# A change to a kernel

A Trainium2 kernel in raw Bass. Each change is traced through the code before it is run; then its result is given, and at the end why.

## The inputs

From the reference program:

~~~python
kernel_name = 'mk_sandwich_d1_jaxref_r4_7fc7d1'
_drawn_inputs = setup_inputs
def setup_inputs(seed: int=0):
    np.random.seed(seed)
    _w = jnp.asarray
    def _L0_attn_setup():
        import jax, jax.numpy as jnp
        import numpy as np
        B, S, D = (2, 512, 256)
        H = 16
        HD = D // H
        SCALE = HD ** (-0.5)
        key = jax.random.key(seed)
        ks = jax.random.split(key, 9)
        init = lambda k, shape: jax.random.normal(k, shape, dtype=jnp.float32) * (1.0 / np.sqrt(shape[-1]))
        return {'x': jax.random.normal(ks[0], (B, S, D), dtype=jnp.float32), 'wq': init(ks[1], (D, D)), 'bq': jnp.zeros((D,), jnp.float32), 'wk': init(ks[2], (D, D)), 'bk': jnp.zeros((D,), jnp.float32), 'wv': init(ks[3], (D, D)), 'bv': jnp.zeros((D,), jnp.float32), 'wo': init(ks[4], (D, D)), 'bo': jnp.zeros((D,), jnp.float32)}
    _L0_attn_in = _L0_attn_setup()
    def _L0_ffn_setup():
        import jax, jax.numpy as jnp
        import numpy as np
        TOP_K = 2
        key = jax.random.key(seed)
        ks = jax.random.split(key, 6)
        B, S, D, E = (8, 1024, 256, 8)
        s = 1.0 / np.sqrt(D)
        return {'x': jax.random.normal(ks[0], (B, S, D), dtype=jnp.float32), 'Wr': jax.random.normal(ks[1], (D, E), dtype=jnp.float32) * s, 'br': jnp.zeros((E,), dtype=jnp.float32), 'W1': jax.random.normal(ks[2], (E, D, D), dtype=jnp.float32) * s, 'b1': jnp.zeros((E, D), dtype=jnp.float32), 'W2': jax.random.normal(ks[3], (E, D, D), dtype=jnp.float32) * s, 'b2': jnp.zeros((E, D), dtype=jnp.float32)}
    _L0_ffn_in = _L0_ffn_setup()
    _d = {'L0_attn_x': _L0_attn_in['x'], 'L0_attn_wq': _L0_attn_in['wq'], 'L0_attn_bq': _L0_attn_in['bq'], 'L0_attn_wk': _L0_attn_in['wk'], 'L0_attn_bk': _L0_attn_in['bk'], 'L0_attn_wv': _L0_attn_in['wv'], 'L0_attn_bv': _L0_attn_in['bv'], 'L0_attn_wo': _L0_attn_in['wo'], 'L0_attn_bo': _L0_attn_in['bo'], 'L0_ffn_Wr': _L0_ffn_in['Wr'], 'L0_ffn_br': _L0_ffn_in['br'], 'L0_ffn_W1': _L0_ffn_in['W1'], 'L0_ffn_b1': _L0_ffn_in['b1'], 'L0_ffn_W2': _L0_ffn_in['W2'], 'L0_ffn_b2': _L0_ffn_in['b2']}
    _x0 = _d['L0_attn_x']
    _d['L0_attn_x'] = jax.random.normal(jax.random.fold_in(jax.random.key(seed), 1), (4, 2048, 256), dtype=_x0.dtype)
    del _x0
    return _d
def setup_inputs(seed=0):
    import zlib
    import numpy as np
    out = dict(_drawn_inputs(seed))
    spreads = {'L0_attn_bq': (0.0, 0.1),
     'L0_attn_bk': (0.0, 0.1),
     'L0_attn_bv': (0.0, 0.1),
     'L0_attn_bo': (0.0, 0.1),
     'L0_ffn_br': (0.0, 0.1),
     'L0_ffn_b1': (0.0, 0.1),
     'L0_ffn_b2': (0.0, 0.1)}
    factors = {}
    for name, (base, spread) in spreads.items():
        noise = np.random.default_rng([zlib.crc32(name.encode()), seed]).standard_normal(out[name].shape)
        drawn = base * np.exp(spread * noise) if base else spread * noise
        out[name] = jnp.asarray(drawn.astype(out[name].dtype))
    for name, factor in factors.items():
        out[name] = (out[name] * factor).astype(out[name].dtype)
    return out
~~~

## The kernel

This version passes the check below. Parts that the changes do not touch are left out, as marked.

~~~python
from contextlib import ExitStack
import concourse.bass as bass
from concourse import mybir
F32 = mybir.dt.float32
BF16 = mybir.dt.bfloat16
I32 = mybir.dt.int32
ALU = mybir.AluOpType
ACT = mybir.ActivationFunctionType
AX = mybir.AxisListType
P = 128
B, S, D = 4, 2048, 256
H, HD = 16, 16
E = 8
KD = D // P
CH = 512
TT = CH // P
NC = S // CH
NT = S // P
# ... lines 19 to 24 stand in the diff
SETS = [[(0, 0), (0, 1), (1, 0), (1, 1)], [(0, 2), (2, 0)]]
HALF = P // 2
KA = HD * len(SETS[0])
KB = HD * len(SETS[1])
HP = HG // 2
class Chain:
    def __init__(self, eng, sem, base):
        self.eng, self.sem, self.base, self.n = eng, sem, base, 0
    def mark(self, ins):
        self.n += 1
        ins.then_inc(self.sem, 1)
    def wait(self):
        self.eng.wait_ge(self.sem, self.base + self.n)
LN_MARKS = 4
class LayerNorm:
    def __init__(self, nc, sb, name):
        self.nc = nc
        self.stats = sb(name + "_stats", [P, TT, 6], F32)
        self.tmp = sb(name + "_tmp", [P, 4, TT], F32)
        self.mean = sb(name + "_mean", [P, TT], F32)
        self.var = sb(name + "_var", [P, TT], F32)
        self.std = sb(name + "_std", [P, TT], F32)
        self.rstd = sb(name + "_rstd", [P, TT], F32)
# ... lines 48 to 73 left out
class Constants:
    IDENT, EPS_SET, BUILT = 2, 3, 9 + E
    LOADS = 4
    def __init__(self, nc, ctx):
        def sb(name, shape, dt):
            return ctx.enter_context(nc.sbuf_tensor(name, shape, dt))
        self.nc = nc
        self.ident = sb("ident", [P, P], F32)
        self.query_of = sb("query_of", [P, P], BF16)
        self.later = sb("later", [P, P], BF16)
        self.eps = sb("eps", [P, 1], F32)
        self.place = sb("place", [1, E], F32)
        self.wo = sb("wo", [P, KD, D], F32)
        self.bo = sb("bo", [P, D], F32)
        self.wr = sb("wr", [P, KD, E], F32)
        self.br = sb("br", [1, E], F32)
        self.set = ctx.enter_context(nc.semaphore("const_set"))
        self.loaded = ctx.enter_context(nc.semaphore("const_loaded"))
# ... lines 92 to 98 left out
    def build_rest(self, pool):
# ... lines 100 to 102 left out
        at = 5
        for step, (to, op, first, fill) in enumerate(((self.query_of, ALU.not_equal, 0, 2.0 ** 70),
                                                      (self.query_of, ALU.not_equal, 1, 1.0))):
            for h in range(2):
                half = to[h * HALF:(h + 1) * HALF, :]
                ins = self.nc.gpsimd.affine_select(out=half, in_=half, compare_op=op, fill=fill, base=first,
                                                   pattern=[[-1, P]], channel_multiplier=2)
            ins.then_inc(self.set, 1)
            at += 1
            pool.wait_ge(self.set, at)
        for to_fill, op, fill in ((1, ALU.not_equal, -2.0 ** -30), (1, ALU.is_ge, -2.0 ** 40)):
            for h in range(2):
                half = self.later[h * HALF:(h + 1) * HALF, :]
                ins = self.nc.gpsimd.affine_select(out=half, in_=half, compare_op=op, fill=fill, base=to_fill,
                                                   pattern=[[-1, P]], channel_multiplier=2)
            ins.then_inc(self.set, 1)
            at += 1
            pool.wait_ge(self.set, at)
        for e in range(E):
            pool.wait_ge(self.set, at + e)
            self.nc.gpsimd.memset(self.place[:, e:e + 1], float(e - E)).then_inc(self.set, 1)
    def load(self, sp, ins):
        sp.dma_start(self.wo[:, :], ins["wo"].rearrange("(k p) n -> p k n", p=P)).then_inc(self.loaded, 16)
        sp.dma_start(self.wr[:, :], ins["wr"].rearrange("(k p) n -> p k n", p=P)).then_inc(self.loaded, 16)
        sp.dma_start(self.bo[:, :], ins["bo"].partition_broadcast(P)).then_inc(self.loaded, 16)
        sp.dma_start(self.br[:, :], ins["br"].unsqueeze(0)).then_inc(self.loaded, 16)
class Chunks:
    def __init__(self, nc, ctx, ins, o_scr, inv_scr):
        def sb(name, shape):
            return ctx.enter_context(nc.sbuf_tensor(name, shape, F32))
        def sem(name):
            return ctx.enter_context(nc.semaphore(name))
        self.nc, self.o_scr, self.inv_scr = nc, o_scr, inv_scr
        self.x_t = ins["x"].rearrange("b (c t p) d -> (b c) p t d", p=P, t=TT)
        self.outT = sb("b_outT", [P, 2, CH])
        self.out_stored = [sem(f"b_out_stored{p}") for p in range(2)]
        self.x_sb = sb("c_x", [P, 2, TT, D])
        self.cc = sb("c_cc", [P, NC, KD, CH])
        self.inv = sb("c_inv", [P, NC, KD, CH])
        self.pair_sums = sb("b_pair_sums", [P, 2 * HG * S // P])
        self.sums_ld = sem("b_sums_ld")
        self.sums_inv = sem("b_sums_inv")
        self.inv_stored = sem("b_inv_stored")
        self.x_ld = [sem(f"c_x_ld{p}") for p in range(2)]
        self.first_ld = sem("c_first_ld")
        self.cc_ld = [sem(f"c_cc_ld{c}") for c in range(NC)]
    def load_x(self, eng, n, p):
        eng.dma_start(self.x_sb[:, p], self.x_t[bass.ds(n, 1)].rearrange("a p t d -> p (a t) d")
                      ).then_inc(self.x_ld[p], 16)
    def load_sums(self, sp, q):
# ... lines 153 to 156 left out
        sp.dma_start(self.pair_sums[:, :], self.o_scr[bass.ds(q * 2 * HG, 2 * HG), HD:HD + 1, :]
                     .rearrange("h o (a n) -> h (o a) n", n=2 * HG * S // P)).then_inc(self.sums_ld, 16)
# ... lines 159 to 161 left out
    def store_inverses(self, sp, q):
        sp.wait_ge(self.sums_inv, q + 1)
        sp.dma_start(self.inv_scr[bass.ds(q * 2 * HG, 2 * HG), :]
                     .rearrange("h (a n) -> (h a) n", n=2 * HG * S // P), self.pair_sums[:, :]
                     ).then_inc(self.inv_stored, 16)
    def load_ctx(self, eng, b, c, done):
        for k in range(KD):
            heads = bass.ds(b * H + k * 2 * HG, 2 * HG)
            eng.dma_start(self.cc[:, c, k], self.o_scr[heads, 0:HD, c * CH:(c + 1) * CH]).then_inc(done, 16)
            eng.dma_start(self.inv[:, c, k], self.inv_scr[heads, c * CH:(c + 1) * CH].unsqueeze(1)
                          .to_broadcast([2 * HG, HD, CH])).then_inc(done, 16)
    LOADS = 4
    def load_first(self, eng):
        for c in range(NC):
            self.load_ctx(eng, 0, c, self.first_ld)
            if c < 2:
                self.load_x(eng, c, c)
class Groups:
    LOADS = 2 * 2 * sum(map(len, SETS)) + 2
# ... lines 181 to 194 stand in the diff
    def load_part(self, sp, at, g, part):
        per_side = 2 * sum(map(len, SETS))
        if part < 2 * per_side:
            t, rest = divmod(part, per_side)
            p, n = divmod(rest, per_side // 2)
            i, s = (0, n) if n < len(SETS[0]) else (1, n - len(SETS[0]))
            row = p * HALF + s * HD
            sp.dma_start((self.qT, self.kT)[t][row:row + HD, g, :, i],
                         self.qk_scr[t, SETS[i][s][t], bass.ds(at * HG * HD, HG * HD), :]
# ... lines 204 to 219 stand in the diff
        bqs = sb("a_bqs", [P, KD], F32)
        bvb = sb("a_bv", [P, D], F32)
        x_sb = sb("a_x", [P, 2, TT, D], F32)
# ... lines 223 to 233 stand in the diff
        v_set = sem("a_v_set")
        b_scaled = sem("a_b_scaled")
        chain_s = sem("a_chain")
        var_done = sem("a_var_done")
# ... lines 238 to 256 stand in the diff
            for b in range(B):
                body(b, b == B - 1)
        @block.sync
        def _(sp):
            sp.dma_start(x_sb[:, 0], x_t[0]).then_inc(x_ld[0], 16)
            for i, name in enumerate(("wq", "wk", "wv")):
                sp.dma_start(w[:, i], ins[name].rearrange("(k p) n -> p k n", p=P)).then_inc(w_ld, 16)
            with nc.allow_non_contiguous_dma(reason="512 words of bias"):
                for i, name in enumerate(("bq", "bk")):
                    sp.dma_start(bqk[:, i], ins[name].rearrange("(k p) -> p k", p=P)).then_inc(w_ld, 16)
# ... lines 267 to 276 stand in the diff
                    p = c % 2
                    if not (last and c >= NC - 3):
                        sp.wait_ge(xn_done, n + 2)
                        load_x(n + 3, 1 - p)
                    if last and c == NC - 1:
                        sp.wait_ge(last_v, 1)
                        store_v(b, c)
                    for i, (lo, hi) in enumerate(portions(last, c)):
                        sp.wait_ge(chunk_done, n + 1 + 1 + i)
                        for at in range(lo, hi):
                            t, m = divmod(at, KD)
                            sp.dma_start(qk_scr[t, :, bass.ds(b * D + m * P, P), c * CH:(c + 1) * CH]
                                         .rearrange("s p n -> p s n"), parts[:, p, at]).then_inc(stored[p], 16)
                    if not (last and c == NC - 1):
                        store_v(b, c)
                    if last and c == 0:
                        for q in range(2):
                            sp.wait_ge(stored[q], 16 + 16 * STORES * NC // 2)
                        groups.load(sp, 0, 0)
            def load_x(n, p):
                sp.dma_start(x_sb[:, p], x_t[bass.ds(n, 1)].rearrange("a p t d -> p (a t) d")).then_inc(x_ld[p], 16)
            consts.load(sp, ins)
# ... lines 299 to 316 stand in the diff
            def variance(b, c):
                chain = Chain(v, chain_s, (b * NC + c) * LN_MARKS)
                v.wait_ge(x_ld[c % 2], (b * 2 + c // 2 + 1) * 16)
                ln.variance(chain, x_sb[:, c % 2], var_done)
                return chain
            def normalise(chain, b, c):
                v.wait_ge(std_done, b * NC + c + 1)
                ln.normalise(chain, x_sb[:, c % 2], xn[:, c % 2]).then_inc(xn_done, 1)
            def add_v(n, p):
# ... lines 326 to 332 stand in the diff
                return ins_
            def body(b, last):
                for c in range(NC):
                    n = b * NC + c
                    p = c % 2
                    after = (b, c + 2) if c + 2 < NC else None if last else (b + 1, c + 2 - NC)
# ... lines 339 to 341 left out
                    if last and c == NC - 1:
                        v.wait_ge(stored[p], 16 + (b * 2 + c // 2) * 16 * STORES)
                        add_v(n, p).then_inc(last_v, 1)
                    for i, (lo, hi) in enumerate(portions(last, c)):
                        v.wait_ge(hi_done, n + 1 + i)
                        nc.vector.tensor_tensor(rest[:, lo:hi], full[:, lo:hi], parts[:, p, lo:hi, 0],
# ... lines 348 to 350 left out
                    for i, (lo, hi) in enumerate(portions(last, c)):
                        v.wait_ge(mid_done, n + 1 + i)
                        low = nc.vector.tensor_tensor(parts[:, p, lo:hi, 2], rest[:, lo:hi], parts[:, p, lo:hi, 1],
                                                      ALU.subtract)
                        if last and c == NC - 1:
                            low.then_inc(chunk_done, 1)
                    if not (last and c == NC - 1):
# ... lines 358 to 364 stand in the diff
        @block.scalar
        def _(act):
            def root(b, c):
                act.wait_ge(var_done, b * NC + c + 1)
                ln.root(consts.eps, std_done)
            def copy_xT(b, c):
                act.wait_ge(turned, b * NC + c + 1)
                nc.scalar.copy(xT[:, c % 2], psT[:, :, :]).then_inc(xT_done, 1)
            def body(b, last):
                for c in range(NC):
# ... lines 375 to 377 left out
                    for i in range(2 * KD):
                        act.wait_ge(qk_done, n * 2 * KD + i + 1)
                        t, m = divmod(i, KD)
                        nc.scalar.activation(full[:, i], psQK[:, i], ACT.Identity,
                                             bias=bqs[:, m:m + 1] if t == 0 else bqk[:, 1, m:m + 1],
                                             scale=SCALE if t == 0 else 1.0).then_inc(full_s, 1)
                    if after:
                        copy_xT(*after)
                    act.wait_ge(stored[p], 16 + (b * 2 + c // 2) * 16 * STORES)
                    for lo, hi in portions(last, c):
                        act.wait_ge(full_s, n * 2 * KD + hi)
                        nc.scalar.copy(parts[:, p, lo:hi, 0], full[:, lo:hi]).then_inc(hi_done, 1)
# ... lines 390 to 393 left out
                    for i, (lo, hi) in enumerate(portions(last, c)):
                        act.wait_ge(rest_done, n + 1 + i)
                        nc.scalar.copy(parts[:, p, lo:hi, 1], rest[:, lo:hi]).then_inc(mid_done, 1)
            act.wait_ge(consts.set, consts.EPS_SET)
            for p in range(2):
                act.sem_inc(stored[p], 16)
# ... lines 400 to 404 left out
        @block.tensor
        def _(pe):
            def turn(b, c):
                pe.wait_ge(xn_done, b * NC + c + 1)
                for k in range(KD):
                    for t in range(TT):
                        ins_ = nc.tensor.transpose(psT[:, k, t * P:(t + 1) * P], xn[:, c % 2, t, k * P:(k + 1) * P],
                                                   ident[:, :])
                ins_.then_inc(turned, 1)
            def body(b, last):
                for c in range(NC):
                    n = b * NC + c
                    p = c % 2
                    pe.wait_ge(xT_done, n + 1)
                    for i in range(2 * KD):
                        t, m = divmod(i, KD)
                        for k in range(KD):
                            ins_ = nc.tensor.matmul(psQK[:, i], w[:, t, k, m * P:(m + 1) * P], xT[:, p, k],
                                                    start=(k == 0), stop=(k == KD - 1))
                        ins_.then_inc(qk_done, 1)
# ... lines 425 to 429 left out
                    for t in range(TT):
                        for k in range(KD):
                            ins_ = nc.tensor.matmul(psV[:, t], xT[:, p, k, t * P:(t + 1) * P], w[:, 2, k],
                                                    start=(k == 0), stop=(k == KD - 1))
                    ins_.then_inc(v_done, 1)
            pe.wait_ge(consts.set, consts.IDENT)
# ... lines 436 to 441 left out
KEY_STEPS = [(g, c, kt) for g in range(2) for c in range(NC) for kt in range(TT * (c + 1))]
# ... lines 443 to 445 left out
NPAIR = B * NG // 2
# ... lines 447 to 449 left out
def units(c, qt, pc):
# ... lines 451 to 454 left out
    return [(h,) for h in range(HG)]
# ... lines 456 to 474 left out
def width(c, qt, pc):
    return min(CH, (TT * c + qt + 1) * P - pc * CH)
# ... lines 477 to 480 left out
def step_cost(j):
    cols = [0, 0]
    for i, s in enumerate((j, j - PV_LAG)):
        if 0 <= s < BK:
            _, c, kt = KEY_STEPS[s]
            cols[i] = CH - max(0, kt - TT * c) * P
# ... lines 487 to 489 left out
def pair_jobs(done, until, even=None):
    jobs = [MAX_JOBS[i % len(MAX_JOBS)] for i in range(done, until)]
    jobs = [(x[0], x[1] + i // len(MAX_JOBS), *x[2:]) for i, x in enumerate(jobs, done)]
# ... lines 493 to 523 left out
               for j, slots in enumerate(steps) for slot in slots for job in slot if job[0] == "turn_max")
LEAD = next(n for n in range(len(MAX_JOBS)) if in_time(pair_jobs(n, n + len(MAX_JOBS))))
N_LEAD = sum(x[1] == 0 for x in MAX_JOBS[:LEAD])
BODY_JOBS = pair_jobs(LEAD, LEAD + len(MAX_JOBS))
FIRST = next(n for n in range(LEAD + 1) if in_time(pair_jobs(n, LEAD + len(MAX_JOBS), BODY_JOBS)))
FIRST_JOBS = pair_jobs(FIRST, LEAD + len(MAX_JOBS), BODY_JOBS)
LEAD_JOBS = [x for x in MAX_JOBS[:FIRST] if x[1] == 0]
# ... lines 531 to 550 stand in the diff
        psO = pb("b_psO", [P, CH], F32)
        nm_ld = [[sem(f"b_nm{p}{c}") for c in range(NC)] for p in range(2)]
        ring_full = sem("b_ring_full")
        ring_free = sem("b_ring_free")
        nm_done = sem("b_nm_done")
        scored = sem("b_scored")
        exp_done = sem("b_exp_done")
        stood = sem("b_stood")
        masked = sem("b_masked")
# ... lines 560 to 566 stand in the diff
                body(it, BODY_JOBS, False)
            body(NPAIR - 1, LAST_JOBS, True)
        def chunk_index(it, g, c):
            return it * CHUNKS + g * NC + c
        @block.sync
        def _(sp):
            def place_max(q, g, c, r):
                sp.wait_ge(ring_free, r + 1)
                for h in range(HG):
                    row = h % 2 * HALF + KB
                    sp.dma_start(qT[row:row + 1, g % 2, h // 2, 1, c * CH:(c + 1) * CH]
                                 .rearrange("o (q n) -> o q n", n=P),
                                 nmT[h * TT:(h + 1) * TT, c % 2, :]).then_inc(nm_ld[g % 2][c], 16)
            def store_out(it, g, c):
                sp.wait_ge(out_copied, chunk_index(it, g, c) + 1 + 1)
                sp.dma_start(chunks.o_scr[bass.ds(it * 2 * HG + g * HG, HG), :, c * CH:(c + 1) * CH]
                             .rearrange("h e n -> (h e) n"), outT[:, c % 2]).then_inc(out_stored[c % 2], 16)
            def load_slice(it, j, at, g, n):
                per_step = Groups.LOADS // LOAD_STEPS
                sp.wait_ge(scored, 2 * (it * BK + j))
                for part in range(n * per_step, (n + 1) * per_step):
                    groups.load_part(sp, at, g, part)
            def body(it, steps, last):
                i = len(LEAD_JOBS) if steps is FIRST_JOBS else N_LEAD
                for j, slots in enumerate(steps):
# ... lines 592 to 595 left out
                    if j == SUMS_AT and steps is not FIRST_JOBS:
                        chunks.load_sums(sp, it - 1)
                    if j == INVERT_AT + 4 and steps is not FIRST_JOBS:
                        chunks.store_inverses(sp, it - 1)
                    if j > PV_LAG and ends_chunk(j - PV_LAG - 1):
                        store_out(it, *KEY_STEPS[j - PV_LAG - 1][:2])
                    if j == BK - 8 and last:
                        sp.wait_ge(chunks.inv_stored, 16 * (NPAIR - 1))
                        chunks.load_first(sp)
                    if it > 0 and j == LOAD_AT:
                        sp.wait_ge(pv_done, it * BK + PBUF)
                    if not last and j == GK + PV_LAG + 1:
                        sp.wait_ge(pv_done, it * BK + GK + PBUF)
# ... lines 609 to 614 stand in the diff
            for r, job in enumerate(LEAD_JOBS):
                if job[0] == "turn_max":
                    place_max(*job[1:], r)
            pairs(sp, body)
        @block.gpsimd
        def _(pool):
            def body(it, steps, last):
                for j, (g, c, kt) in enumerate(KEY_STEPS):
                    i = kt - TT * c
                    if i >= 0:
# ... lines 625 to 627 left out
                        nc.gpsimd.affine_select(out=tile, in_=tile, compare_op=ALU.is_ge, fill=0.0, base=0,
                                                pattern=[[0, HG], [1, P]], channel_multiplier=-1
                                                ).then_inc(masked, 1)
            pairs(pool, body)
        @block.vector
        def _(v):
            def do(job, r, bank, it):
                if job[0] == "max":
# ... lines 636 to 639 left out
                    nc.vector.tensor_reduce(
                        pmax[:, c % 2].rearrange("p (h t) n -> p h t n", t=TT)[:, heads[0]:heads[-1] + 1:2, qt, pc],
                        ring[:, bank, 0:k * w].rearrange("p (k w) -> p k w", k=k), AX.X, ALU.max).then_inc(ring_free, 1)
                    if ends:
                        v.wait_ge(ring_free, r + 1)
                        nc.vector.tensor_reduce(nmax[:, c % 2], pmax[:, c % 2, :, 0:c + 1], AX.X, ALU.max,
                                                negate=True).then_inc(nm_done, 1)
                else:
# ... lines 648 to 650 left out
                    count = (it + q + (0 if c < 2 and g == 0 else 1)) * 16 * HG
                    if not (isinstance(count, int) and count == 0):
                        v.wait_ge(nm_ld[bg][bc], count)
                    nc.vector.tensor_copy(nmT[:, c % 2], ring[0:HG * TT, bank, 0:P]).then_inc(ring_free, 1)
            def body(it, steps, last):
                i = len(LEAD_JOBS) if steps is FIRST_JOBS else N_LEAD
                for j, slots in enumerate(steps):
                    if j == INVERT_AT and steps is not FIRST_JOBS:
                        chunks.invert_sums(v, it - 1)
# ... lines 660 to 665 left out
        @block.scalar
        def _(act):
            def body(it, steps, last):
                for j in range(BK + PV_LAG):
                    if j < BK:
                        g, c, kt = KEY_STEPS[j]
                        off = max(0, kt - TT * c) * P
                        act.wait_ge(pv_done, it * BK + j + 1 - PBUF + PBUF)
                        for s in range(2):
                            act.wait_ge(scored, it * 2 * BK + 2 * j + s + 1)
                            nc.scalar.activation(prob[:, j % PBUF, 2 * s:2 * s + 2, off:CH],
                                                 psS[:, 2 * s:2 * s + 2, off:CH], ACT.Exp).then_inc(exp_done, 1)
                    s = j - PV_LAG
                    if s >= 0 and ends_chunk(s):
                        g, c, _ = KEY_STEPS[s]
                        act.wait_ge(pv_done, it * BK + s + 1 + PBUF)
                        before = it * CHUNKS // 2 + g * NC // 2 + c // 2
                        if not (isinstance(before, int) and before == 0):
                            act.wait_ge(out_stored[c % 2], before * 16)
# ... lines 685 to 690 stand in the diff
            def do(job, r, bank, it):
                if not (isinstance(r, int) and r < BANKS):
                    pe.wait_ge(ring_free, r + 1 - BANKS)
                if job[0] == "max":
                    _, q, g, c, qt, pc, heads, ends = job
                    t = TT * c + qt
                    w = width(c, qt, pc)
                    if c == qt == pc == heads[0] == 0:
                        pe.wait_ge(loaded[g], (it + q + 1) * 16 * LOADS)
                    half = heads[0] % 2 * HALF
                    own = slice(half, half + KA)
                    for i, h in enumerate(heads):
# ... lines 703 to 706 left out
                        ins_ = nc.tensor.matmul(ring[:, bank, i * w:(i + 1) * w],
                                                qT[own, g, h // 2, 0, t * P:(t + 1) * P],
                                                kT[own, g, h // 2, 0, pc * CH:pc * CH + w],
                                                start=pc < c, stop=True, skip_group_check=pc == c)
                    ins_.then_inc(ring_full, 1)
                    return heads[0] % 2
                else:
                    _, q, g, c = job
                    pe.wait_ge(nm_done, chunk_index(it + q, g, c) + 1)
                    nc.tensor.transpose(ring[0:HG * TT, bank, 0:P], nmax[:, c % 2], ident[:, :]
                                        ).then_inc(ring_full, 1)
                    return 1
            def body(it, steps, last):
                i = len(LEAD_JOBS) if steps is FIRST_JOBS else N_LEAD
                behind = 1
                for j, slots in enumerate(steps):
                    for s in range(SLOTS_OF_STEP):
                        if s < 2 and j < BK:
                            g, c, kt = KEY_STEPS[j]
                            off = max(0, kt - TT * c) * P
                            if kt == 0 and s == 0:
                                pe.wait_ge(nm_ld[g][c], (it + 1) * 16 * HG)
                            pe.wait_ge(exp_done, it * 2 * BK + 2 * j + s - 1 + 2)
                            for ab, rows in enumerate((KA, KB + 1)):
                                for p in (1 - behind, behind):
                                    own = slice(p * HALF, p * HALF + rows)
                                    ins_ = nc.tensor.matmul(psS[:, 2 * s + p, off:CH],
                                                            kT[own, g, s, ab, kt * P:(kt + 1) * P],
                                                            qT[own, g, s, ab, c * CH + off:(c + 1) * CH],
                                                            start=ab == 0, stop=ab == 1)
                            ins_.then_inc(scored, 1)
                        jj = j - PV_LAG
                        if s == 2 and 0 <= jj < BK:
                            g, c, kt = KEY_STEPS[jj]
                            off = max(0, kt - TT * c) * P
                            if kt >= TT * c:
                                diag = sum(1 for (_, c2, k2) in KEY_STEPS[:jj + 1] if k2 >= TT * c2)
                                pe.wait_ge(masked, it * (2 * NT) + diag)
                            else:
                                pe.wait_ge(exp_done, it * 2 * BK + 2 * (jj + 1) + 2)
# ... lines 747 to 754 stand in the diff
                        for job in slots[s]:
# ... lines 756 to 764 stand in the diff
        eng.wait_ge(sem, count)
def stage_c(nc, ins, consts, chunks, out):
    with ExitStack() as ctx:
        def sb(name, shape, dt):
            return ctx.enter_context(nc.sbuf_tensor(name, shape, dt))
        def pb(name, shape, dt):
            return ctx.enter_context(nc.psum_tensor(name, shape, dt))
        def sem(name):
            return ctx.enter_context(nc.semaphore(name))
        ident, wo, wr, place = consts.ident, consts.wo, consts.wr, consts.place
        x_sb, cc, inv, x_ld, cc_ld = chunks.x_sb, chunks.cc, chunks.inv, chunks.x_ld, chunks.cc_ld
# ... lines 776 to 778 left out
        yT = sb("c_yT", [P, KD, NC, CH], F32)
# ... lines 780 to 785 left out
        hT = sb("c_hT", [P, 2, KD, CH], F32)
# ... lines 787 to 794 left out
        psT = pb("c_psT", [P, KD, CH], F32)
        psA = pb("c_psA", [P, TT, D], F32)
        psH = pb("c_psH", [P, 2, CH], F32)
        psO = pb("c_psO", [P, TT, D], F32)
# ... lines 799 to 822 left out
        stored = [sem(f"c_stored{p}") for p in range(2)]
        W_LOADS = 4
        out_t = out.rearrange("b (c t p) d -> (b c) p t d", p=P, t=TT)
        block = ctx.enter_context(nc.Block())
        def ahead(b, c, k):
            b, c = b + (c + k) // NC, (c + k) % NC
            n = b * NC + c
            return None if isinstance(n, int) and not 0 <= n < B * NC else (b, c, n)
        def steps(eng, step):
            for c in range(NC):
                step(-1, c)
            for b in range(B):
                for c in range(NC):
                    step(b, c)
        def to_route(b, c):
            if isinstance(b, int) and b == -1:
                return 0 if c == NC - 2 else None
            return b + 1 if c == NC - 1 and not (isinstance(b, int) and b == B - 1) else None
        @block.sync
        def _(sp):
            def load_experts(b):
# ... lines 844 to 848 left out
                for i in range(2):
                    sp.dma_start(w1e[:, i], ins["w1"][bass.ds(e[i], 1)].rearrange("a (k p) n -> p (a k) n", p=P)
                                 ).then_inc(w1_ld, 16)
                    with nc.allow_non_contiguous_dma(reason="256 words of bias"):
                        sp.dma_start(b1e[:, i], ins["b1"][bass.ds(e[i], 1)].rearrange("a (k p) -> p (a k)", p=P)
                                     ).then_inc(w1_ld, 16)
                sp.wait_ge(o_read, b * NC + 1)
                for i in range(2):
                    sp.dma_start(w2e[:, i], ins["w2"][bass.ds(e[i], 1)].rearrange("a (k p) n -> p (a k) n", p=P)
                                 ).then_inc(w2_ld, 16)
                    sp.dma_start(b2e[:, i], ins["b2"][bass.ds(e[i], 1)].rearrange("a d -> (a d)")
                                 .partition_broadcast(P)).then_inc(w2_ld, 16)
            def step(b, c):
                new = ahead(b, c, 4)
                if isinstance(b, int) and b == -1 and c == 1:
                    chunks.store_inverses(sp, NPAIR - 1)
                if new and not (isinstance(b, int) and new[2] < 2):
                    sp.wait_ge(x1_done, new[2] - 1)
                    chunks.load_x(sp, new[2], new[1] % 2)
                if to_route(b, c) is not None:
                    load_experts(to_route(b, c))
                if ahead(b, c, 0):
                    n = b * NC + c
                    sp.wait_ge(out_done, n + 1)
                    sp.dma_start(out_t[bass.ds(n, 1)].rearrange("a p t d -> p (a t) d"), out_sb[:, c % 2]
                                 ).then_inc(stored[c % 2], 16)
            chunks.load_sums(sp, NPAIR - 1)
            steps(sp, step)
            for p in range(2):
                sp.wait_ge(stored[p], 16 + 16 * B * NC // 2)
        @block.gpsimd
        def _(pool):
            def step(b, c):
                new = ahead(b, c, 4)
                if new:
                    b, c, n = new
                    if not (isinstance(n, int) and n < NC):
                        pool.wait_ge(a_done, n + 1 - NC)
                        if c == 0:
                            pool.wait_ge(chunks.inv_stored, 16 * NPAIR)
                        pool.sem_inc(stood, 1)
                        chunks.load_ctx(pool, b, c, cc_ld[c])
                    if isinstance(n, int) and n < NC:
                        pool.wait_ge(chunks.first_ld, NC * 16 * chunks.LOADS)
                    else:
                        pool.wait_ge(cc_ld[c], b * 16 * chunks.LOADS)
# ... lines 895 to 898 left out
        @block.vector
        def _(v):
            def take_projection(b, c, n):
                v.wait_ge(a_done, n + 1)
                nc.vector.tensor_tensor(attn[:, :, :], psA[:, :, :],
                                        consts.bo[:, :].unsqueeze(1).to_broadcast([P, TT, D]), ALU.add
# ... lines 905 to 919 left out
            def route(b):
                chain = Chain(v, chain_r, b * 9)
                v.wait_ge(logits, b + 1)
                chain.mark(nc.vector.tensor_tensor(rt[:, 0], psA[0:1, 0, 0:E], consts.br[:, :], ALU.add))
                for i in range(2):
                    score, equal, where = rt[:, 3 * i], rt[:, 3 * i + 1], rt[:, 3 * i + 2]
                    top, at = best[:, 2 * i:2 * i + 1], best[:, 2 * i + 1:2 * i + 2]
# ... lines 927 to 932 left out
                    chain.mark(nc.vector.tensor_reduce(at, where, AX.X, ALU.min))
                    chain.wait()
                    if i == 0:
                        chain.mark(nc.vector.tensor_scalar(equal, place[:, :], at, -3.0e38, ALU.is_equal, ALU.mult))
# ... lines 937 to 940 left out
            def experts_end(b, c, n):
# ... lines 942 to 952 left out
                nc.vector.scalar_tensor_tensor(out=ffn[:, :, :], in0=psO[:, :, :], scalar=0.5,
# ... lines 954 to 961 left out
                v.wait_ge(stored[p], 16 + (b * 2 + c // 2) * 16)
                nc.vector.tensor_tensor(out_sb[:, p], x1[:, c], ffn[:, :, :], ALU.add).then_inc(out_done, 1)
            def step(b, c):
                first = isinstance(b, int) and b == -1
                if first and c == 1:
                    chunks.invert_sums(v, NPAIR - 1)
# ... lines 968 to 975 left out
            v.wait_ge(consts.set, consts.BUILT)
            v.wait_ge(consts.loaded, 16 * consts.LOADS)
            v.sem_inc(o_read, 1)
            for p in range(2):
                v.sem_inc(stored[p], 16)
            steps(v, step)
        @block.scalar
        def _(act):
# ... lines 984 to 991 left out
            def root_x1(b, c, n):
                act.wait_ge(var_x, n + 1)
                ln_x.root(consts.eps, std_x)
# ... lines 995 to 997 left out
            def root_attn(b, c, n):
                act.wait_ge(var_a, n + 1)
                ln_a.root(consts.eps, std_a)
            def root_ffn(b, c, n):
                act.wait_ge(var_f, n + 1)
                ln_f.root(consts.eps, std_f)
# ... lines 1004 to 1011 left out
        @block.tensor
        def _(pe):
            def project(b, c, n):
# ... lines 1015 to 1018 left out
                for t in range(TT):
                    for k in range(KD):
                        ins_ = nc.tensor.matmul(psA[:, t], cc[:, c, k, t * P:(t + 1) * P], wo[:, k],
                                                start=(k == 0), stop=(k == KD - 1))
                ins_.then_inc(a_done, 1)
            def turn_y(b, c, n):
                pe.wait_ge(y_done, n + 1)
                wait_for(pe, yT_done, n)
                for k in range(KD):
                    for t in range(TT):
                        ins_ = nc.tensor.transpose(psT[:, k, t * P:(t + 1) * P], y[:, t, k * P:(k + 1) * P],
                                                   ident[:, :])
                ins_.then_inc(y_turned, 1)
            def score_experts(b, n):
                pe.wait_ge(yT_done, n + 1)
                pe.wait_ge(a_read, n + 3)
                for k in range(KD):
                    ins_ = nc.tensor.matmul(psA[0:1, 0, 0:E], yT[:, k, 0, 0:1], wr[:, k],
                                            start=(k == 0), stop=(k == KD - 1))
                ins_.then_inc(logits, 1)
            def hidden(b, c, n):
# ... lines 1040 to 1042 left out
                for i in range(2 * KD):
                    e, m = divmod(i, KD)
                    pe.wait_ge(gelu_done, n * 2 * KD + i - 1 + 2)
                    for k in range(KD):
                        ins_ = nc.tensor.matmul(psH[:, i % 2], w1e[:, e, k, m * P:(m + 1) * P], yT[:, k, c],
                                                start=(k == 0), stop=(k == KD - 1))
                    ins_.then_inc(h_done, 1)
            def outer(b, c, n):
# ... lines 1051 to 1053 left out
                for t in range(TT):
                    for i in range(2 * KD):
# ... lines 1056 to 1058 left out
                        ins_ = nc.tensor.matmul(psO[:, t], hT[:, e, m, t * P:(t + 1) * P], w2e[:, e, m],
                                                start=(i == 0), stop=(i == 2 * KD - 1))
                ins_.then_inc(o_done, 1)
            def step(b, c):
                first = isinstance(b, int) and b == -1
                order = ((0, hidden), (1, score_experts), (0, outer), (2, turn_y), (4, project))
# ... lines 1065 to 1067 left out
                    which = ahead(b, c, k)
                    if part is score_experts:
                        if to_route(b, c) is not None and (k == 2) == first:
                            score_experts(to_route(b, c), to_route(b, c) * NC)
                    elif which:
                        part(*which)
            pe.wait_ge(consts.loaded, 16 * consts.LOADS)
# ... lines 1075 to 1081 stand in the diff
        consts = Constants(nc, outer)
# ... lines 1083 to 1090 stand in the diff
          "br": "L0_ffn_br", "w1": "L0_ffn_W1", "b1": "L0_ffn_b1", "w2": "L0_ffn_W2", "b2": "L0_ffn_b2"}
def kernel(**inputs):
    import numpy as _np
    import concourse.bacc as _bacc
    from concourse import mybir as _mybir
    from concourse.bass_utils import run_bass_kernel_spmd as _run
    nc = _bacc.Bacc("TRN2", target_bir_lowering=False, num_devices=1)
    arrays, aps = {}, {}
    for short, name in _NAMES.items():
        a = _np.ascontiguousarray(inputs[name])
        arrays[f"in_{name}"] = a
        aps[short] = nc.dram_tensor(f"in_{name}", a.shape, _mybir.dt.from_np(a.dtype), kind="ExternalInput").ap()
    out = nc.dram_tensor("out_0", (B, S, D), F32, kind="ExternalOutput").ap()
# ... lines 1104 to 1106 left out
~~~

## The check

Each version is built for the chip and then run in the instruction-level simulator with its race detector on. The run must end, and the outputs must be finite and agree with the reference within bounds. A version can fail by a data race, a semaphore race, a deadlock, NaN or inf, wrong values, a read of memory that it has not written, or a refusal by the build. The simulator fills memory that was never written with NaN and refuses most reads of bytes that still belong to an earlier tile.

## Change 1, to the kernel above

~~~diff
--- before.py
+++ after.py
@@ -19,6 +19,7 @@
 HG = 4
 NG = H // HG
 VW = 32
+VC = HD + 1
 EPS = 1e-5
 SCALE = float(HD) ** -0.5
 NEG = -1e30
@@ -181,14 +182,18 @@
     SET_ONES = 2
     def __init__(self, nc, ctx, qk_scr, v_scr):
         self.nc, self.qk_scr, self.v_scr = nc, qk_scr, v_scr
+        self.ones_set = ctx.enter_context(nc.semaphore("g_ones_set"))
         self.qT = ctx.enter_context(nc.sbuf_tensor("g_qT", [P, 2, HP, 2, S], BF16))
         self.kT = ctx.enter_context(nc.sbuf_tensor("g_kT", [P, 2, HP, 2, S], BF16))
-        self.vS = ctx.enter_context(nc.sbuf_tensor("g_v", [P, 2, NT, HG * VW], F32))
+        self.pmax = ctx.enter_context(nc.sbuf_tensor("b_pmax", [P, 2, HG * TT, NC], F32))
+        self.nmax = ctx.enter_context(nc.sbuf_tensor("b_nmax", [P, 2, HG * TT], F32))
+        self.nmT = ctx.enter_context(nc.sbuf_tensor("b_nmT", [HG * TT, 2, P], BF16))
+        self.vS = ctx.enter_context(nc.sbuf_tensor("g_v", [P, 2, NT, HG * VC], F32))
         self.loaded = [ctx.enter_context(nc.semaphore(f"g_loaded{p}")) for p in range(2)]
-    def write_ones(self, done):
+    def write_ones(self):
         for p in range(2):
             row = p * HALF + KB
-            self.nc.gpsimd.memset(self.kT[row:row + 1, :, :, 1, :], 1.0).then_inc(done, 1)
+            self.nc.gpsimd.memset(self.kT[row:row + 1, :, :, 1, :], 1.0).then_inc(self.ones_set, 1)
     def load(self, sp, at, g):
         for part in range(self.LOADS):
             self.load_part(sp, at, g, part)
@@ -204,16 +209,29 @@
                          .rearrange("(s p d) n -> p d s n", p=2, d=HD)[p]).then_inc(self.loaded[g], 16)
         else:
             t = (part - 2 * per_side) * NT // 2
-            sp.dma_start(self.vS[:, g, t:t + NT // 2], self.v_scr[bass.ds(at, 1), t * P:(t + NT // 2) * P]
-                         .rearrange("a (t p) n -> p (a t) n", p=P)).then_inc(self.loaded[g], 16)
-def stage_a(nc, ins, qk_scr, v_scr, consts, groups, chunks):
+            b, own = at // NG, at % NG * HG * VC
+            sp.dma_start(self.vS[:, g, t:t + NT // 2], self.v_scr[b, t * P:(t + NT // 2) * P, own:own + HG * VC]
+                         .rearrange("(t p) n -> p t n", p=P)).then_inc(self.loaded[g], 16)
+class Stores:
+    PER_CHUNK = 2 * KD + 1
+    def __init__(self, nc, ctx):
+        self.v_sb = ctx.enter_context(nc.sbuf_tensor("a_v", [P, 2, TT, H * VC], F32))
+        self.parts = ctx.enter_context(nc.sbuf_tensor("a_parts", [P, 2, 2 * KD, 3, CH], BF16))
+        self.stored = [ctx.enter_context(nc.semaphore(f"a_stored{p}")) for p in range(2)]
+        self.turns_read = ctx.enter_context(nc.semaphore("a_xT_done"))
+        self.full = ctx.enter_context(nc.semaphore("a_full_done"))
+        self.last_v = ctx.enter_context(nc.semaphore("a_last_v"))
+    def wait_all(self, eng):
+        for p in range(2):
+            eng.wait_ge(self.stored[p], 16 + 16 * self.PER_CHUNK * B * NC // 2)
+def stage_a(nc, block, sems, ins, qk_scr, v_scr, consts, groups, chunks, stores):
     with ExitStack() as ctx:
         def sb(name, shape, dt):
             return ctx.enter_context(nc.sbuf_tensor(name, shape, dt))
         def pb(name, shape, dt):
             return ctx.enter_context(nc.psum_tensor(name, shape, dt))
         def sem(name):
-            return ctx.enter_context(nc.semaphore(name))
+            return sems.enter_context(nc.semaphore(name))
         ident = consts.ident
         w = sb("a_w", [P, 3, KD, D], F32)
         bqk = sb("a_bqk", [P, 2, KD], F32)
@@ -223,11 +241,10 @@
         xn = sb("a_xn", [P, 2, TT, D], F32)
         xT = chunks.cc[:, 0:2]
         full, rest = (chunks.inv[:, i:i + 2].rearrange("p b k n -> p (b k) n") for i in (0, 2))
-        v_sb = sb("a_v", [P, 2, TT, H * VW], F32)
-        parts = sb("a_parts", [P, 2, 2 * KD, 3, CH], BF16)
+        v_sb, parts, stored = stores.v_sb, stores.parts, stores.stored
         ln = LayerNorm(nc, sb, "a_ln")
+        psQK = pb("a_psQK", [P, 2 * KD, CH], F32)
         psT = pb("a_psT", [P, KD, CH], F32)
-        psQK = pb("a_psQK", [P, 2 * KD, CH], F32)
         psV = pb("a_psV", [P, TT, D], F32)
         w_ld = sem("a_w_ld")
         x_ld = [sem(f"a_x_ld{p}") for p in range(2)]
@@ -238,19 +255,15 @@
         std_done = sem("a_std_done")
         xn_done = sem("a_xn_done")
         turned = sem("a_turned")
-        xT_done = sem("a_xT_done")
+        xT_done, full_s, last_v = stores.turns_read, stores.full, stores.last_v
         qk_done = sem("a_qk_done")
-        full_s = sem("a_full_done")
         hi_done = sem("a_hi_done")
         rest_done = sem("a_rest_done")
         mid_done = sem("a_mid_done")
-        last_v = sem("a_last_v")
         v_done = sem("a_v_done")
         chunk_done = sem("a_chunk_done")
-        stored = [sem(f"a_stored{p}") for p in range(2)]
-        STORES = 2 * KD + NG
+        STORES = Stores.PER_CHUNK
         x_t = ins["x"].rearrange("b (c t p) d -> (b c) p t d", p=P, t=TT)
-        block = ctx.enter_context(nc.Block())
         def portions(last, c):
             return [(0, KD), (KD, 2 * KD)] if last and c == NC - 1 else [(0, 2 * KD)]
         def batches(eng, body):
@@ -267,10 +280,8 @@
             sp.dma_start(bvb[:, :], ins["bv"].partition_broadcast(P)).then_inc(w_ld, 16)
             sp.dma_start(x_sb[:, 1], x_t[1]).then_inc(x_ld[1], 16)
             def store_v(b, c):
-                for g in range(NG):
-                    sp.dma_start(v_scr[bass.ds(b * NG + g, 1), c * CH:(c + 1) * CH, :]
-                                 .rearrange("a (t p) n -> p (a t) n", p=P),
-                                 v_sb[:, c % 2, :, g * HG * VW:(g + 1) * HG * VW]).then_inc(stored[c % 2], 16)
+                sp.dma_start(v_scr[b, c * CH:(c + 1) * CH, :].rearrange("(t p) n -> p t n", p=P), v_sb[:, c % 2]
+                             ).then_inc(stored[c % 2], 16)
             def body(b, last):
                 for c in range(NC):
                     n = b * NC + c
@@ -299,18 +310,14 @@
             sp.wait_ge(xn_done, 1)
             load_x(2, 0)
             batches(sp, body)
-            for p in range(2):
-                sp.wait_ge(stored[p], 16 + 16 * STORES * B * NC // 2)
         @block.gpsimd
         def _(pool):
             consts.build_first(pool)
-            nc.gpsimd.memset(v_sb[:, :, :, :], 0.0).then_inc(v_set, 1)
+            nc.gpsimd.memset(v_sb[:, :, :, :].rearrange("p b t (h e) -> p (b t h) e", e=VC)[:, :, HD:HD + 1],
+                             1.0).then_inc(v_set, 1)
             pool.wait_ge(v_set, 1)
-            nc.gpsimd.memset(v_sb[:, :, :, :].rearrange("p b t (h e) -> p (b t h) e", e=VW)[:, :, HD:HD + 1],
-                             1.0).then_inc(v_set, 1)
-            pool.wait_ge(v_set, 2)
-            groups.write_ones(v_set)
-            pool.wait_ge(v_set, 2 + Groups.SET_ONES)
+            groups.write_ones()
+            pool.wait_ge(groups.ones_set, Groups.SET_ONES)
             consts.build_rest(pool)
         @block.vector
         def _(v):
@@ -326,7 +333,7 @@
                 v.wait_ge(v_done, n + 1)
                 for t in range(0, TT, 2):
                     ins_ = nc.vector.tensor_tensor(
-                        v_sb[:, p, t:t + 2].rearrange("p t (h e) -> p t h e", e=VW)[:, :, :, 0:HD],
+                        v_sb[:, p, t:t + 2].rearrange("p t (h e) -> p t h e", e=VC)[:, :, :, 0:HD],
                         psV[:, t:t + 2].rearrange("p t (h e) -> p t h e", e=HD),
                         bvb[:, :].rearrange("p (h e) -> p h e", e=HD).unsqueeze(1).to_broadcast([P, 2, H, HD]),
                         ALU.add)
@@ -358,7 +365,7 @@
                         add_v(n, p).then_inc(chunk_done, 1)
             normalise(variance(0, 0), 0, 0)
             normalise(variance(0, 1), 0, 1)
-            v.wait_ge(v_set, 2)
+            v.wait_ge(v_set, 1)
             v.wait_ge(w_ld, 6 * 16)
             nc.vector.tensor_scalar(bqs[:, :], bqk[:, 0], SCALE, None, ALU.mult).then_inc(b_scaled, 1)
             batches(v, body)
@@ -531,20 +538,18 @@
 LAST_JOBS = pair_jobs(LEAD, len(MAX_JOBS))
 N_BODY = sum(len(slot) for slots in BODY_JOBS for slot in slots)
 assert N_BODY % BANKS == 0 and BK % PBUF == 0
-def stage_b(nc, consts, groups, chunks):
+def stage_b(nc, block, sems, consts, groups, chunks, stores):
     with ExitStack() as ctx:
         def sb(name, shape, dt):
             return ctx.enter_context(nc.sbuf_tensor(name, shape, dt))
         def pb(name, shape, dt):
             return ctx.enter_context(nc.psum_tensor(name, shape, dt))
         def sem(name):
-            return ctx.enter_context(nc.semaphore(name))
+            return sems.enter_context(nc.semaphore(name))
         ident, query_of, later = consts.ident, consts.query_of, consts.later
         qT, kT, vS, loaded = groups.qT, groups.kT, groups.vS, groups.loaded
         prob = sb("b_prob", [P, PBUF, HG, CH], F32)
-        pmax = sb("b_pmax", [P, 2, HG * TT, NC], F32)
-        nmax = sb("b_nmax", [P, 2, HG * TT], F32)
-        nmT = sb("b_nmT", [HG * TT, 2, P], BF16)
+        pmax, nmax, nmT = groups.pmax, groups.nmax, groups.nmT
         outT, out_stored = chunks.outT, chunks.out_stored
         psS = pb("b_psS", [P, HG, CH], F32)
         ring = pb("b_ring", [P, BANKS, CH], F32)
@@ -560,7 +565,6 @@
         pv_done = sem("b_pv_done")
         out_copied = sem("b_out_copied")
         LOADS = Groups.LOADS
-        block = ctx.enter_context(nc.Block())
         def pairs(eng, body):
             body(0, FIRST_JOBS, False)
             for it in range(1, NPAIR - 1):
@@ -609,6 +613,8 @@
                     if it > 0 and LOAD_AT <= j < LOAD_AT + LOAD_STEPS:
                         load_slice(it, j, it * 2 + 1, 1, j - LOAD_AT)
                     if not last and GK + PV_LAG < j <= GK + PV_LAG + LOAD_STEPS:
+                        if it == 0:
+                            stores.wait_all(sp)
                         load_slice(it, j, it * 2 + 2, 0, j - GK - PV_LAG - 1)
                 store_out(it, 1, NC - 1)
             groups.load(sp, 1, 1)
@@ -685,6 +691,7 @@
                         nc.scalar.copy(outT[:, c % 2], psO[:, :]).then_inc(out_copied, 1)
             act.sem_inc(exp_done, 2)
             act.sem_inc(out_copied, 1)
+            act.wait_ge(stores.last_v, 1)
             pairs(act, body)
         @block.tensor
         def _(pe):
@@ -747,8 +754,8 @@
                             if kt == 0:
                                 pe.wait_ge(out_copied, chunk_index(it, g, c) + 1)
                             for h in range(HG):
-                                ins_ = nc.tensor.matmul(psO[h * VW:(h + 1) * VW, off:CH],
-                                                        vS[:, g, kt, h * VW:(h + 1) * VW],
+                                ins_ = nc.tensor.matmul(psO[h * VW:h * VW + VC, off:CH],
+                                                        vS[:, g, kt, h * VC:(h + 1) * VC],
                                                         prob[:, jj % PBUF, h, off:CH],
                                                         start=(kt == 0), stop=(kt == TT * (c + 1) - 1))
                             ins_.then_inc(pv_done, 1)
@@ -756,9 +763,14 @@
                             behind = do(job, it * N_BODY + i, i % BANKS, it)
                             i += 1
             pe.wait_ge(consts.set, consts.BUILT)
+            pe.wait_ge(groups.ones_set, Groups.SET_ONES)
             pe.sem_inc(pv_done, PBUF)
+            pe.wait_ge(stores.turns_read, B * NC)
             for r, job in enumerate(LEAD_JOBS):
+                if r == KD:
+                    pe.wait_ge(stores.last_v, 1)
                 do(job, r, r % BANKS, 0)
+            pe.wait_ge(stores.full, B * NC * 2 * KD)
             pairs(pe, body)
 def wait_for(eng, sem, count):
     if not (isinstance(count, int) and count <= 0):
@@ -1075,7 +1087,7 @@
             steps(pe, step)
 def program(nc, ins, out):
     qk_scr = nc.dram_tensor("qk_parts", (2, 3, B * D, S), BF16, kind="Internal").ap()
-    v_scr = nc.dram_tensor("v_ones", (B * NG, S, HG * VW), F32, kind="Internal").ap()
+    v_scr = nc.dram_tensor("v_ones", (B, S, H * VC), F32, kind="Internal").ap()
     o_scr = nc.dram_tensor("out_sums", (B * H, VW, S), F32, kind="Internal").ap()
     inv_scr = nc.dram_tensor("inverse_sums", (B * H, S), F32, kind="Internal").ap()
     with ExitStack() as outer:
@@ -1083,8 +1095,10 @@
         chunks = Chunks(nc, outer, ins, o_scr, inv_scr)
         with ExitStack() as ctx:
             groups = Groups(nc, ctx, qk_scr, v_scr)
-            stage_a(nc, ins, qk_scr, v_scr, consts, groups, chunks)
-            stage_b(nc, consts, groups, chunks)
+            stores = Stores(nc, ctx)
+            block = ctx.enter_context(nc.Block())
+            stage_a(nc, block, outer, ins, qk_scr, v_scr, consts, groups, chunks, stores)
+            stage_b(nc, block, outer, consts, groups, chunks, stores)
         stage_c(nc, ins, consts, chunks, out)
 _NAMES = {"x": "L0_attn_x", "wq": "L0_attn_wq", "bq": "L0_attn_bq", "wk": "L0_attn_wk", "bk": "L0_attn_bk",
           "wv": "L0_attn_wv", "bv": "L0_attn_bv", "wo": "L0_attn_wo", "bo": "L0_attn_bo", "wr": "L0_ffn_Wr",
~~~

### Trace

1. The hunks in order.
   - `VC = HD + 1` = 17 is new.
   - Groups gains `ones_set`, takes over `pmax`, `nmax` and `nmT`, and narrows `vS` to HG*17 columns.
   - `load_part` indexes `v_scr` as [b, rows, columns].
   - A new `Stores` holds `v_sb`, `parts`, `stored`, `turns_read`, `full` and `last_v`.
   - Stage A and stage B share one Block, with stage semaphores in the outer stack. `psQK` is placed before `psT`.
   - `STORES` goes from 8 to 5, with one V store per chunk.
   - The final `stored` wait leaves stage A, and the zero memset of `v_sb` is dropped.
   - In stage B, `stores.wait_all` runs at `it == 0`, act waits on `last_v`, and PE waits on `ones_set`, `turns_read`, `last_v` and `full`.
   - The PV matmul writes 17 rows per head.
   - `v_scr` becomes (B, S, 272).

2. V layout. `v_sb` column h*17+e is stored whole to `v_scr[b, ...]`. For at=0, own=0; for at=1, own=68; for at=5, b=1 and own=68; for at=15, b=3 and own=204, ending at 272. The destination is [128, 8, 68] and the source [128, 8, 68]. The matmul reads `h * VC:(h + 1) * VC`, so head 3 reads 51..67. `at` is a Python int, because `pairs` and `batches` are Python loops. The layout agrees.

3. Without the zero memset, is every `v_sb` word written before its store? The memset of column 16 of each 17 covers both buffers. DVE adds fill 0:16 for t pairs 0 and 2. DVE waits `v_set >= 1`, and the store follows an increment made by a later DVE add, so each byte has a writer. `v_set` reaches 1 only, and its two printed waits both ask 1.

4. Store counts. Each chunk issues 4 part DMAs and 1 V DMA = 5*16 = 80. Seed 16. Batch 0 per parity: 16+2*80 = 176, which is the wait before `groups.load(sp, 0, 0)`. Last chunk: act and DVE wait 16+7*80 = 576. `wait_all` asks 16+16*5*8 = 656, and the increments total 16+8*80 = 656. Chunk n+2's parts wait for chunk n's full count, so increments of different chunks do not mix.

5. DRAM reads by stage B. `groups.load(sp, 1, 1)` reads batch 0 (rows 64..127 of D), already complete by the 176 wait, which sp itself made. at=2 and later come after `wait_all` on the same queue, which blocks issue until 656. at=3 is loaded at it=1, later still. This replaces the wait removed from the end of stage A.

6. PSUM overlay. Stage A: `psQK` banks 0-3, `psT` 4-5, `psV` 6-7. Stage B: `psS` 0-3, then `ring`, then `psO`. With `BANKS` = 3, the value the eight banks allow at most, ring is 4-6 and `psO` is 7.
   - Does PE overwrite `psT` too soon? `turns_read` >= 16 means all 16 act copies are complete.
   - Ring bank 2 (bank 6) waits `last_v`, set on the final `add_v` after both `psV` reads. r=0 and r=1 touch only 4 and 5.
   - Could LEAD_JOBS have fewer than three entries? Step 0 of the pair needs `nm_ld[0][0]`, which needs the maxima of all four query tiles and a turn, so there are more.
   - `psS` waits `full` >= 4*4*4 = 64; act increments 4 per chunk for 16 chunks. This closes banks 0-3, including bank sharing.

7. `psO` rows 17..31 of each quadrant are no longer written, yet `nc.scalar.copy(outT[:, c % 2], psO[:, :])` reads all 128 rows. Is that NaN or unwritten memory? Bank 7 is the second half of `psV`: `psV[:, t]` for t=2,3 was written with M=128 rows and 2*256 = 512 columns. The rows therefore hold finite V values. They go to `o_scr` rows 17..31; `load_ctx` reads 0:HD and `load_sums` reads HD:HD+1, so they never reach a result. The Trainium skill's PSUM page states that `first_mm` clears bits and not data, so stale rows stay as they are. Ordering of that old write: PE V matmul, `v_done`, `add_v`, `last_v`, and act waits `last_v` before stage B. The order is held; only a simulator that forgets contents at a new allocation would object.

8. SBUF overlay. `prob` reuses stage A's w, biases, x_sb, xn and LayerNorm buffers. Its first writer is act's Exp.
   - w and xT: PE reads end by the last V matmul, before `last_v`; the PSUM page states that matmuls complete in program order.
   - bvb: read by `add_v`, before `last_v`.
   - bqs and bqk: act's own biases; Exp also waits `scored`, which follows PE's `full` wait.
   - xn: last read by transposes, before `turned` and `turns_read`.
   - x_sb and LayerNorm: normalise of the last chunk precedes its transposes.
   `parts` and `v_sb` are in Stores and remain allocated until the shared Block closes, so late stores are not overlaid.

9. DVE in stage B writes `pmax`, `nmax` and `nmT`, now in Groups and disjoint from stage A tensors. No barrier is needed for them. `cc` and `inv` are loaded again by `load_first`, after sp waited the last `chunk_done`; that follows act's hi and mid copies and DVE's last subtraction. xT's reader ended before `last_v`, which sp also waited.

10. Constants across the removed barrier. kT's row of ones: two memsets, `ones_set` = 2, PE waits 2. query_of and later: PE waits BUILT. Group loads write rows 0..31 and 64..95 of slot 1, while ones sit at row 32 and 96, disjoint.

11. Deadlock. Order in the last batch: DVE `add_v` needs `v_done` and stored >= 576, neither needing stage B. sp's stage B begins after `chunk_done` of the last chunk. PE lead jobs need `loaded[0]`, issued at last c=0, and ring_free from DVE after its stage A. `full` depends on act's stage A only. act's stage B wait on `last_v` depends on PE and DVE stage A. No cycle appears.

12. Space. Stage B gains 8704 + 24576 and loses 7680 of `vS`, about 25 KiB per partition net. Groups, Stores, chunks and constants come to about 158 KB. `PBUF` is on an unprinted line; each slot costs 8192 bytes, so 5 or 6 slots fit under 208 KiB and 8 would not. The total cannot be formed. Outer semaphores add a few dozen, below the 256 on the core, of which some are reserved.

13. Operands. A 17-row output starting at 0, 32, 64 or 96 is a legal column tile, and its fp32 slice is element-aligned. Two functions per engine in one Block rest on the builder, which no line shows refusing.

14. Forecast: every wait lost with the barrier has a replacement. The riskiest new access is act's read of unwritten `psO` rows, closed by `psV` having filled bank 7 and by act's wait on `last_v`. Remaining doubt lies in the unprinted `PBUF` and the shared Block. A pass is expected.

Verdict before the run: it passes the check (chance of passing: 79 in 100).

### Result

The version read memory that it had not written, or went out of bounds.

~~~text
RuntimeError: Attempt to read data for psum tensor b_psO (id: 6) accessed memory that's potentially conflicting with
  - a_psV (line 232, 
~~~

## Trying a fix

Step 7 names this access: act's copy of `psO` reads rows 17..31 of each quadrant, which only `a_psV` filled, and `b_psO` (id: 6) is refused there. The message is cut after line 232. One memset of `psO` supplies every word without narrowing copy or store.

~~~diff
--- before.py
+++ after.py
@@ -638,4 +638,6 @@
         @block.vector
         def _(v):
+            v.wait_ge(stores.last_v, 1)
+            nc.vector.memset(psO[:, :], 0.0).then_inc(out_copied, 1)
             def do(job, r, bank, it):
                 if job[0] == "max":
@@ -691,5 +693,4 @@
                         nc.scalar.copy(outT[:, c % 2], psO[:, :]).then_inc(out_copied, 1)
             act.sem_inc(exp_done, 2)
-            act.sem_inc(out_copied, 1)
             act.wait_ge(stores.last_v, 1)
             pairs(act, body)
~~~

The memset follows the last `psV` read through `last_v`, and its increment replaces act's seed, so the first PV matmul waits for it and every count stays. Matmuls write 17 rows and leave the zeros beside them. No space is added, and DVE waits only on its own stage A. The main risk is a second overlay or ordering fault across the removed barrier that this early refusal hid. Chance of passing: 77 in 100.

The patched version passed the check.

The run confirms that the refusal came from `psO` words not written as `b_psO`, and the check reported no second fault behind it; the patched version was not run on a chip. The memset cures the fault and keeps the change. The first PV matmul now waits for DVE's memset instead of act's seed. The zeros still travel through `outT` to `o_scr` rows 17..31, where nothing reads them.

## Why change 1 failed

The rule comes from the check: most reads of bytes that still belong to an earlier tile are refused, this copy's among them, however well the old write is ordered. Before the change the matmul wrote `h * VW:(h + 1) * VW`, all 32 rows of each quadrant, so the copy was covered.

A chip would likely not be harmed (not run): the stale rows never reach a result.

The trace in hindsight. Step 7 found the exact read and dismissed it. It argued that the rows "hold finite V values", then wrote that "only a simulator that forgets contents at a new allocation would object". The check is run in a simulator that refuses such a read, so that clause was the forecast to make.

Comparing the 17-row output slice with the 128-row `psO[:, :]` settled the result before the run. Step 14 repeated the error by calling the access closed by `psV` having filled the bank.

The argument in step 7 about where the rows go is sound, but it bears on output values, not on the refusal. Recounted, these figures hold: 176, 576 and 656 for `stored`, 64 for `full`, 16 for `turns_read`, and 7680 bytes saved in `vS`.

To carry over. When a change narrows what is written to a tensor that reuses another tensor's bytes, in PSUM or SBUF, compare it with what the later instructions read, here the rows of the evacuating copy. Under this check, most reads of leftover data of the earlier tensor are refused even if the result never uses it.
